# A change to a kernel

A Trainium2 kernel in raw Bass. Each change is traced through the code before it is run; then its result is given, and at the end why.

## The inputs

From the reference program:

~~~python
kernel_name = 'mk_recurrent_d2_jaxref_r8_f7e1cc'
~~~

The reference program's inputs, by name, type and shape:

~~~text
L0_attn_x: float32 [4, 256, 256]
L0_attn_Wq: float32 [256, 256]
L0_attn_Wk: float32 [256, 256]
L0_attn_Wv: float32 [256, 256]
L0_attn_Wo: float32 [256, 256]
L0_ffn_router_weight: float32 [16, 256]
L0_ffn_router_bias: float32 [16]
L0_ffn_gate_up_proj: float32 [16, 256, 512]
L0_ffn_gate_up_proj_bias: float32 [16, 512]
L0_ffn_down_proj: float32 [16, 256, 256]
L0_ffn_down_proj_bias: float32 [16, 256]
L1_attn_Wqk: float32 [256, 256]
L1_attn_bqk: float32 [256]
L1_attn_Wv: float32 [256, 256]
L1_attn_bv: float32 [256]
L1_attn_Wu: float32 [256, 256]
L1_attn_bu: float32 [256]
L1_attn_Wo: float32 [256, 256]
L1_attn_bo: float32 [256]
L1_attn_ln_g: float32 [256]
L1_attn_ln_b: float32 [256]
L1_ffn_router_w: float32 [256, 32]
L1_ffn_w_gate: float32 [32, 256, 96]
L1_ffn_w_up: float32 [32, 256, 96]
L1_ffn_w_down: float32 [32, 96, 256]
L1_ffn_ws_gate: float32 [256, 512]
L1_ffn_ws_up: float32 [256, 512]
L1_ffn_ws_down: float32 [512, 256]
~~~

## The kernel

This version passes the check below. Parts that the changes do not touch are left out, as marked.

~~~python
import concourse.bass as bass
from concourse import mybir
from contextlib import ExitStack
P = 128
D = 256
KD = D // P
TOK = 1024
NTT = TOK // P
TOPK = 4
HEADS, DH = 16, 16
BATCH, SEQ = 4, 256
HALF = 8
# ... lines 13 to 21 left out
NT0, NT1 = tiles_needed(E0), tiles_needed(E1)
C_ID, C_IOTA, C_TOK, C_MASK, C_TRI, C_BD, C_COS, C_SIN, C_PMOD, C_END = (
# ... lines 24 to 45 left out
def build_program(nc, x, consts, wqkv0, wo0, wr0, rb0, gub0, dnb0, gu0, dn0,
# ... lines 47 to 50 left out
    with ctx:
# ... lines 52 to 56 left out
        ys_dram = [nc.dram_tensor(f"sorted_rows{n}", (nt * P, D), f32, kind="Internal").ap()
                   for n, nt in ((0, NT0), (1, NT1))]
        cst = sb("cst", [P, C_END])
        ident = cst[:, C_ID:C_ID + P]
        iota = cst[:, C_IOTA:C_IOTA + P]
        tokid = cst[:, C_TOK:C_TOK + NTT]
        bdiag = cst[:, C_BD:C_BD + P]
# ... lines 64 to 69 left out
        big = sb("experts", [P, E0 * KD * 2 * F0 + E0 * KD * D])
# ... lines 71 to 76 left out
        wsdn_sb = big[:, off:off + 4 * D].rearrange("p (k n) -> p k n", k=4)
        off += 4 * D
        wo1_sb = big[:, off:off + KD * D].rearrange("p (k n) -> p k n", k=KD)
        off += KD * D
        lng_sb, bo1_sb = big[:, off:off + D], big[:, off + D:off + 2 * D]
        assert off + 2 * D <= GU0
        wqkv_sb = sb("wqkv", [P, KD, 3 * D])
        wo0_sb = sb("wo0", [P, KD, D])
        b768_sb = sb("b768", [P, 3 * D])
        lnb_sb = sb("lnb", [P, D])
        wr0_sb = sb("wr0", [P, KD, E0])
        wr1_sb = sb("wr1", [P, KD, E1])
# ... lines 89 to 91 left out
        xr = sb("xr", [P, NTT, D])
        xn = sb("xn", [P, NTT, D])
        att = sb("att", [P, 8192])
        til = sb("til", [P, 5120])
        qk_raw = att[:, 0:4096].rearrange("p (t n) -> p t n", t=NTT)
        v_rows = att[:, 4096:6144].rearrange("p (t n) -> p t n", t=NTT)
        xnT0 = att[:, 6144:8192].rearrange("p (k t) -> p k t", k=KD)
        parts = [a.rearrange("p (t w h n) -> p t w h n", t=2, w=2, h=HALF) for a in (att[:, 6144:8192], til[:, 0:2048])]
        ost = xn[:, 6:7, :].rearrange("p o (t n) -> p (o t) n", t=2)
        q1r, v1r, u1r = (att[:, 2048 * n:2048 * (n + 1)].rearrange("p (t n) -> p t n", t=NTT)
# ... lines 102 to 107 stand in the diff
        gbuf = til[:, 1536:2048].rearrange("p (s n) -> p s n", s=2)
        ubuf = til[:, 2048:2560].rearrange("p (s n) -> p s n", s=2)
        sig = til[:, 2560:3072].rearrange("p (s n) -> p s n", s=2)
        hbuf = til[:, 3072:3584].rearrange("p (s n) -> p s n", s=2)
        hT = til[:, 3584:4096].rearrange("p (s k t) -> p s k t", s=2, k=KD)
        ybuf = til[:, 4096:5120].rearrange("p (s n) -> p s n", s=4)
        pr = til[:, 2048:2816].rearrange("p (s n) -> p s n", s=2)
        prT = til[:, 2816:3584].rearrange("p (s n) -> p s n", s=2)
        otb = til[:, 3584:4096]
        oTs = xn[:, 4:6, :]
# ... lines 118 to 124 stand in the diff
        fsig = til[:, 4096:4608].rearrange("p (s n) -> p s n", s=2)
        rou = sb("rou", [P, 3584])
        oh = rou[:, 0:512].bitcast(bf16)
        sl4 = rou[:, 512:1536]
        amat = rou[:, 1536:2560].rearrange("p (s k n) -> p s k n", s=2, k=TOPK)
        bmat = rou[:, 2560:3584].rearrange("p (s k n) -> p s k n", s=2, k=TOPK)
        cg = rou[:, 0:2048].rearrange("p (s k n) -> p s k n", s=2, k=TOPK)
        csum0 = til[:, 4096:4608]
        csum = rou[:, 2048:2560]
        vst = rou[:, 2048:3072].rearrange("p (s t h d) -> p s t h d", s=2, t=2, h=HALF)
# ... lines 135 to 144 stand in the diff
        rstd = sb("rstd", [P, NTT])
        lgt = sb("lgt", [P, NTT * E1])
        top = sb("top", [P, NTT, 8])
        topi = sb("topi", [P, NTT, 8], u32)
# ... lines 149 to 163 left out
        gidx = sb("gidx", [P, NT1], u32)
# ... lines 165 to 173 left out
        ps = ctx.enter_context(nc.psum_tensor("ps", [P, 8, 512], f32))
        psf = ps[:, :, :].rearrange("p b n -> p (b n)")
        s_cst, s_x, s_wr, s_bias, s_wqkv, s_w0, s_w1, s_wqvu1, s_small1, s_tab1 = map(sem, (
# ... lines 177 to 184 left out
        class Layer:
            def __init__(self, n):
# ... lines 187 to 193 left out
                self.xn_stored = sem(f"xn_stored{n}")
# ... lines 195 to 197 left out
                self.qkv_read = sem(f"projected_read{n}")
# ... lines 199 to 220 left out
                self.y_stored = [sem(f"weighted_stored{n}_{j}") for j in range(4)]
                self.icol4 = sem(f"index_rows{n}")
                self.cg_full = [sem(f"four_rows{n}_{j}") for j in range(2)]
                self.cg_read = sem(f"four_rows_read{n}")
                self.f_ready = sem(f"expert_sum_ready{n}")
                self.fsig_ready = sem(f"expert_sum_sigmoid{n}")
                self.g_done = sem(f"block_rows_ready{n}")
        L = [Layer(0), Layer(1)]
        (s_rope, s_hl, s_hi, s_vst, s_vz, s_stkT, s_stk, s_sc, s_mx, s_exp, s_pT, s_pTr, s_pv, s_otr, s_oa, s_rec, s_on,
         s_oT, s_oTr, s_wo, s_s, s_fp, s_f, s_fe, s_sil) = map(sem, (
            "rope_done", "parts_ready", "high_parts_ready", "v_columns_ready", "v_zeros_ready", "stack_turned",
            "stack_ready", "scores_done", "min_ready", "probs_ready", "probsT_done", "probsT_ready", "half_attended",
            "attnT_read", "attn_turned_back", "recip_ready", "attn_ready", "attnT_done", "attnT_ready",
# ... lines 234 to 240 stand in the diff
            "shared_up_done", "shared_sig", "shared_ready", "shared_down_done"))
        def ge(eng, s, v):
            if not isinstance(v, int) or v > 0:
                eng.wait_ge(s, v)
        def run_steps(eng, total, body, first, rounds, stages):
            def step(u, g):
                for lag, every, work in stages:
                    v = u - lag
                    if v % every or (g is None and not 0 <= v < total):
                        continue
                    count = body // every
                    if g is None:
                        work(v // every, v // every % count)
                    else:
                        assert 0 <= v and v + body * (rounds - 1) < total
                        work(g * count + v // every, v // every % count)
            lags = [lag for lag, _, _ in stages]
            for u in range(min(lags), first):
                step(u, None)
            with eng.Fori(0, rounds) as g:
                for c in range(body):
# ... lines 262 to 269 stand in the diff
        @block.sync
        def _(sp):
            sp.dma_start(xr[:, :, :], x.rearrange("(t p) d -> p t d", p=P)).then_inc(s_x, 16)
            sp.dma_start(cst[:, :], consts).then_inc(s_cst, 16)
# ... lines 274 to 280 left out
            sp.dma_start(wr1_sb[:, :, :], wr1).then_inc(s_small1, 16)
            sp.dma_start(b768_sb[:, :], b768.partition_broadcast(P)).then_inc(s_small1, 16)
            sp.dma_start(lnb_sb[:, :], lnrow[1:2, :].partition_broadcast(P)).then_inc(s_small1, 16)
            def store_xn(s):
                for i in range(NTT):
                    sp.wait_ge(s.xn_ready, i + 1)
                    sp.dma_start(xn_dram[s.n][i * P:(i + 1) * P, :], xn[:, i, :]).then_inc(s.xn_stored, 16)
            def store_tiles(s):
                rows = ys_dram[s.n].rearrange("(t p) d -> t p d", p=P)
                with sp.Fori(0, s.NT // 4) as g:
                    for j in range(4):
                        t = g * 4 + j
                        sp.wait_ge(s.y_ready, t + 1)
                        sp.dma_start(rows[t], ybuf[:, j, :]).then_inc(s.y_stored[j], 16)
# ... lines 295 to 305 left out
            sp.dma_start(wsdn_sb, wsdn).then_inc(s_tab1, 16)
            sp.dma_start(wo1_sb, wo1).then_inc(s_tab1, 16)
            sp.dma_start(lng_sb, lnrow[0:1, :].partition_broadcast(P)).then_inc(s_tab1, 16)
            sp.dma_start(bo1_sb, bo1.partition_broadcast(P)).then_inc(s_tab1, 16)
            store_xn(L[1])
            store_tiles(L[1])
            for i in range(NTT):
                sp.wait_ge(L[1].g_done, i + 1)
                sp.dma_start(out[i * P:(i + 1) * P, :], xr[:, i, :]).then_inc(s_out, 16)
            sp.wait_ge(s_out, 16 * NTT)
        @block.gpsimd
        def _(po):
            chain = [0]
            def link(ins):
                chain[0] += 1
                ins.then_inc(s_pool, 1)
                po.wait_ge(s_pool, chain[0])
# ... lines 323 to 326 left out
            def gather_tiles(s):
                ge(po, s.xn_stored, 16 * NTT)
                po.wait_ge(s.idx_ready, 1)
                def one(t, j):
                    if not isinstance(t, int) or t >= 4:
                        po.wait_ge(s.xgT_done, t - 3)
                    po.tensor_copy(idxs[:, j:j + 1], gidx[:, bass.ds(t, 1)]).then_inc(s.icol, 1)
# ... lines 334 to 343 left out
                if s.n == 0:
                    po.memset(vst[:, :, :, :, DH:DH + 1], 1.0).then_inc(s_vz, 1)
                    po.memset(vst[:, :, :, :, DH + 1:], 0.0).then_inc(s_vz, 1)
                    po.wait_ge(s.qkv_read, 2 * NTT)
# ... lines 348 to 353 left out
                with po.Fori(0, s.NT // 4 - 1 - 2 * mixed) as g:
                    four(g + 1 + 2 * mixed)
            def rotate(i, tt, n):
                ct, st = (cst[:, c + 2 * DH * tt:c + 2 * DH * (tt + 1)].rearrange("p (w d) -> p w d", w=2) for c in (C_COS, C_SIN))
                raw = qk_raw[:, bass.ds(i, 1), :].rearrange("p o (w h d) -> p (o w) h d", w=2, d=DH)
                half = DH // 2
                def wide(a, lo, hi):
                    return a[:, :, lo:hi].unsqueeze(2).broadcast_to([P, 2, HEADS, hi - lo])
                po.tensor_tensor(rtmp[:, :, :, 0:half], raw[:, :, :, half:DH], wide(st, 0, half), ALU.mult).then_inc(s_rst, 1)
                po.tensor_tensor(rtmp[:, :, :, half:DH], raw[:, :, :, 0:half], wide(st, half, DH), ALU.mult).then_inc(s_rst, 1)
                po.wait_ge(s_rst, n * 3 + 2)
                here()
                po.tensor_tensor(raw, raw, wide(ct, 0, DH), ALU.mult).then_inc(s_rst, 1)
                po.wait_ge(s_rst, n * 3 + 3)
                here()
                po.tensor_tensor(raw, raw, rtmp[:, :, :, :], ALU.add).then_inc(s_rope, 1)
# ... lines 370 to 377 stand in the diff
                for k in range(TOPK):
                    po.indirect_dma_start(cg[:, j, k, :], None, ys_dram[s.n],
                                          bass.IndirectOffsetOnAxis(ap=idx4[:, j, k:k + 1], axis=0))\
                      .then_inc(s.cg_full[j], 16)
            def tiles_stored(s):
                for j in range(4):
                    po.wait_ge(s.y_stored[j], 16 * (s.NT // 4))
# ... lines 385 to 387 left out
            for full, part, n in ((gub_f, gub_bf, 2 * F0), (dnb_f, dnb_bf, D)):
                for j in range(3):
                    rows = slice(32 * j, 32 * j + E0)
                    for m in range(j):
                        link(po.tensor_copy(bsp[rows, 0:n], full[rows, :]))
                        link(po.tensor_tensor(full[rows, :], full[rows, :], bsp[rows, 0:n], ALU.subtract))
                    link(po.tensor_copy(part[rows, :], full[rows, :]))
            po.engine_nop().then_inc(s_bsp, 1)
# ... lines 396 to 401 left out
            def split(b, j):
# ... lines 403 to 420 left out
                for tt in range(2):
                    for w in range(2):
                        ins = po.tensor_tensor(places(tt, w, 1).bitcast(f32r), twice(raw[tt][:, w, :, :]),
                                               places(tt, w, 0), ALU.subtract)
                ins.then_inc(s_hl, 1)
            def values(b, j):
# ... lines 427 to 429 left out
                po.tensor_tensor(vst[:, j, :, :, 0:DH], v_rows[:, bass.ds(b * 2, 2), HALF * DH * j:HALF * DH * (j + 1)]
                                 .rearrange("p t (h d) -> p t h d", d=DH), one([P, 2, HALF, DH]), ALU.mult).then_inc(s_vst, 1)
            def fetch(b, j):
                po.tensor_copy(idx4[:, j, :], slotu[0][:, bass.ds(b * 2 * TOPK + j * TOPK, TOPK)]).then_inc(L[0].icol4, 1)
                po.wait_ge(L[0].icol4, b * 2 + j + 1)
                here()
                for k in range(TOPK):
                    po.indirect_dma_start(cg[:, j, k, :], None, ys_dram[0],
                                          bass.IndirectOffsetOnAxis(ap=idx4[:, j, k:k + 1], axis=0))                      .then_inc(L[0].cg_full[j], 16)
            def total(b, j):
                if j == 0 and not (isinstance(b, int) and b == 0):
                    po.wait_ge(s_sil, b)
                po.wait_ge(L[0].cg_full[j], b * 64 + 64)
                here()
                po.tensor_tensor(csum0.rearrange("p (k n) -> p k n", k=2), cg[:, j, 0:2, :], cg[:, j, 2:4, :], ALU.add)                  .then_inc(s_fp, 1)
                po.wait_ge(s_fp, b * 2 + j + 1)
                here()
                po.tensor_tensor(fsum[:, j, :], csum0[:, 0:D], csum0[:, D:2 * D], ALU.add).then_inc(s_f, 1)
# ... lines 448 to 454 left out
            with po.Fori(0, BATCH - 1) as b:
# ... lines 456 to 463 left out
            b = BATCH - 1
            fetch(b, 0)
            fetch(b, 1)
            values(b, 1)
            total(b, 0)
            total(b, 1)
# ... lines 470 to 476 stand in the diff
            for c in range(4):
                e = slice(c * 4, c * 4 + 4)
                ac.dma_start(gu0_sb.rearrange("p (e n) -> p e n", e=E0)[:, e, :], gu0[:, e, :]).then_inc(s_w0, 16)
                ac.dma_start(dn0_sb.rearrange("p (e n) -> p e n", e=E0)[:, e, :], dn0[:, e, :]).then_inc(s_w0, 16)
            def norm_and_turn(s):
                ac.wait_ge(s.ve_ready, 1)
                ac.activation(sd[:, :], sd[:, :], ACT.Sqrt).then_inc(s.sd_ready, 1)
                for i in range(NTT):
                    ac.wait_ge(s.xT_done, i + 1)
                    ac.activation(s.xnT[:, :, i * P:(i + 1) * P],
                                  ps[:, i % 2, 0:D].rearrange("p (k t) -> p k t", k=KD), ACT.Copy)\
                      .then_inc(s.xnT_ready, 1)
            def top_exp(s):
                ac.wait_ge(s.wexp_in, 1)
                ac.activation(wraw[:, :, :], wraw[:, :, :], ACT.Exp).then_inc(s.wexp_out, 1)
            def tiles(s):
                ac.wait_ge(s.idx_ready, 1)
                def turn(t, j):
                    ac.wait_ge(s.xgT_done, t + 1)
                    if not isinstance(t, int) or t >= 2:
                        ac.wait_ge(s.gu_done, t - 1)
                    ac.activation(xgT[:, j % 2, :, :], ps[:, j % 2, 0:D].rearrange("p (k t) -> p k t", k=KD), ACT.Copy)\
                      .then_inc(s.xgT_ready, 1)
                def gate(t, j):
                    if s.n == 0:
                        ac.wait_ge(s.g_ready, t + 1)
                        ac.activation(sig[:, j % 2, 0:s.F], gbuf[:, j % 2, :], ACT.Sigmoid, scale=ALPHA)\
                          .then_inc(s.sig_ready, 1)
                    else:
                        ac.wait_ge(s.gu_done, t + 1)
                        if not isinstance(t, int) or t >= 2:
                            ac.wait_ge(s.h_ready, t - 1)
                        ac.activation(sig[:, j % 2, 0:s.F], ps[:, 2 + j % 2, 0:s.F], ACT.Sigmoid)\
                          .then_inc(s.sig_ready, 1)
                def weigh(t, j):
                    ac.wait_ge(s.y_done, t + 1)
                    if not isinstance(t, int) or t >= 4:
# ... lines 514 to 520 stand in the diff
                b0 = 4 + 2 * (i % 2)
                ac.activation(qk_raw[:, i, :], ps[:, b0, :], ACT.Copy).then_inc(L[0].qkv_read, 1)
                ac.activation(v_rows[:, i, :], ps[:, b0 + 1, 0:D], ACT.Copy).then_inc(L[0].qkv_read, 1)
# ... lines 524 to 528 left out
            def stack(n, j):
                ac.wait_ge(s_stkT, n + 1)
                ac.activation(stk[:, j % 2, :, :].bitcast(f32r), ps[:, 0, :].rearrange("p (w t) -> p w t", w=2), ACT.Copy)                  .then_inc(s_stk, 1)
            def probs(h, j):
                ac.wait_ge(s_mx, h * 2 + 2)
                if not isinstance(h, int) or h >= 2:
                    ac.wait_ge(s_pT, h - 1)
                for tt, cols in ((0, slice(0, P)), (1, slice(P, 3 * P))):
                    ins = ac.activation(pr[:, j % 2, cols], ps[:, 1 + j % 2, cols], ACT.Exp,
                                        bias=mxs[:, j % 4, tt:tt + 1], scale=-1.0)
                ins.then_inc(s_exp, 1)
            def turned0(n, j):
                ac.wait_ge(s_oT, n + 1)
                ac.activation(oTs[:, j, :], ps[:, 7, 0:SEQ], ACT.Copy).then_inc(s_oTr, 1)
# ... lines 543 to 547 left out
            def qvu1(i):
                ac.wait_ge(L[1].qkv_done, i + 1)
                b0 = 4 + 2 * (i % 2)
                ac.activation(att[:, 0:6144].rearrange("p (w t n) -> p w t n", w=3, t=NTT)[:, :, i, :],
                              psf[:, b0 * 512:b0 * 512 + 3 * D].rearrange("p (w n) -> p w n", w=3), ACT.Copy)\
                  .then_inc(L[1].qkv_read, 1)
            qvu1(0)
            top_exp(L[1])
# ... lines 556 to 599 stand in the diff
            before = [pe.alloc_register(f"expert_before{j}") for j in range(4)]
            def turn_and_route(s):
                pe.wait_ge(s_cst, 16)
                pe.wait_ge(s_wr if s.n == 0 else s_small1, 32 if s.n == 0 else 48)
                for i in range(NTT + 1):
                    if i < NTT:
# ... lines 606 to 608 left out
                        for k in range(KD):
                            mm = pe.transpose(ps[:, i % 2, k * P:(k + 1) * P], xn[:, i, k * P:(k + 1) * P], ident)
                        mm.then_inc(s.xT_done, 1)
                    if i >= 1:
                        pe.wait_ge(s.xnT_ready, i)
                        for k in range(KD):
                            mm = pe.matmul(ps[:, 2, (i - 1) * s.E:i * s.E], s.xnT[:, k, (i - 1) * P:i * P],
                                           s.wr[:, k, :], start=(k == 0), stop=(k == KD - 1))
                mm.then_inc(s.logits_done, 1)
            def project(s, i):
# ... lines 619 to 623 left out
                if i >= 2:
                    pe.wait_ge(s.qkv_read, (i - 1) * (2 if s.n == 0 else 1))
# ... lines 626 to 650 left out
            def tiles(s):
                pe.wait_ge(s.idx_ready, 1)
                pe.wait_ge(s.qkv_read, NTT * (2 if s.n == 0 else 1))
# ... lines 654 to 660 left out
                def experts(g, j):
# ... lines 662 to 665 left out
                def turn(t, j):
# ... lines 667 to 672 left out
                def up(t, j):
# ... lines 674 to 681 left out
                    for k in range(KD):
                        mm = pe.matmul(ps[:, b0, 0:w], xgT[:, j % 2, k, :], gu[:, bass.ds(e * (KD * w) + k * w, w)],
                                       start=(s.n == 1 and k == 0), stop=(k == KD - 1))
                    mm.then_inc(s.gu_done, 1)
                def turn_h(t, j):
                    pe.wait_ge(s.h_ready, t + 1)
                    if not isinstance(t, int) or t >= 2:
                        pe.wait_ge(s.hT_ready, t - 1)
                    for k in range(s.KF):
                        mm = pe.transpose(ps[0:s.FP, 4 + j % 2, k * P:(k + 1) * P], hbuf[:, j % 2, k * s.FP:(k + 1) * s.FP], ident)
                    mm.then_inc(s.hT_done, 1)
                def down(t, j):
                    e = pe.snap((now if j == 0 else before)[j], min_val=0, max_val=s.E - 1)
                    if not isinstance(t, int) or t >= 2:
                        pe.wait_ge(s.y_ready, t - 1)
                    if s.n == 0:
                        pe.matmul(ps[:, 6 + j % 2, 0:D], selc[:, bass.ds(t, 1)].broadcast_to([96, P]), dnb_bf[:, :],
                                  start=True, stop=False)
                    pe.wait_ge(s.hT_ready, t + 1)
                    for k in range(s.KF):
                        mm = pe.matmul(ps[:, 6 + j % 2, 0:D], hT[0:s.FP, j % 2, k, :],
# ... lines 703 to 709 stand in the diff
            rank(L[0])
            for i in range(2, 5):
                project(L[0], i)
# ... lines 713 to 722 left out
            def turn_stack(n, j):
                if not isinstance(n, int) or n >= 1:
                    pe.wait_ge(s_stk, n)
                half, h = j // 4, 2 * (j % 4)
                for tt in range(2):
                    q, k = (parts[half][:, tt, w, h:h + 2, :].rearrange("p h n -> p (h n)") for w in range(2))
# ... lines 729 to 733 left out
            def scores(h, j):
# ... lines 735 to 737 left out
                rows = slice(64 * (j % 2), 64 * (j % 2) + 64)
# ... lines 739 to 774 left out
            def project0(b, j):
                pe.wait_ge(s_oTr, b * 2 + 2)
                for tt in range(2):
                    for k in range(KD):
                        mm = pe.matmul(ps[:, 7, tt * D:(tt + 1) * D], oTs[:, k, tt * P:(tt + 1) * P], wo0_sb[:, k, :],
                                       start=(k == 0), stop=(k == KD - 1))
# ... lines 781 to 784 left out
            pe.wait_ge(s_s, BATCH)
# ... lines 786 to 791 left out
            for i in range(NTT):
                place(L[1], i)
                if i in (1, 3, 5):
# ... lines 795 to 802 stand in the diff
                        pe.wait_ge(s_shr, n - 1)
# ... lines 804 to 864 stand in the diff
        def _(ve):
            chain = [0]
            def link(ins):
                chain[0] += 1
                ins.then_inc(s_dve, 1)
                ve.wait_ge(s_dve, chain[0])
            def normalise(s):
                for i in range(NTT):
                    if s.n == 0 or i == 0:
                        pass
                    ins = ve.bn_stats(bnst[:, i, :], xr[:, i, :])
                link(ins)
                for i in range(NTT):
                    ins = ve.bn_aggr(mv[:, i, :], bnst[:, i, :])
                link(ins)
                ve.tensor_scalar(sd[:, :], mv[:, :, 1], EPS, None, ALU.add).then_inc(s.ve_ready, 1)
# ... lines 881 to 885 left out
            def route(s):
                E, NT = s.E, s.NT
# ... lines 888 to 896 left out
                for i in range(NTT):
                    ins = ve.max(top[:, i, :], lg[:, i, :])
# ... lines 899 to 901 left out
                for i in range(NTT):
                    ins = ve.max_index(topi[:, i, :], top[:, i, :], lg[:, i, :])
# ... lines 904 to 909 left out
                with nc.allow_low_precision("zeros and ones: a token's four experts differ"):
                    ve.tensor_reduce(mcnt[:, 0:NTT * E].rearrange("p (t e) -> p t e", e=E), ohv.rearrange("p t k e -> p t e k"),
                                     AX.X, ALU.add).then_inc(s.m_ready, 1)
# ... lines 913 to 932 left out
                for i in range(NTT):
# ... lines 934 to 942 left out
                    ve.tensor_scalar(bm[:, :, 0:NT], bm[:, :, 0:NT], tokid[:, i:i + 1], None, ALU.mult).then_inc(s.ab_ready, 1)
# ... lines 944 to 956 left out
                ve.tensor_copy(wtile[:, 0:NT], ps[:, 2, NT:2 * NT]).then_inc(s.idx_ready, 1)
            def tiles(s):
                F = s.F
                def gate(t, j):
                    ve.wait_ge(s.gu_done, t + 1)
                    g, u = ps[:, 2 + j % 2, 0:F], ps[:, 2 + j % 2, F:2 * F]
                    if s.n == 0:
# ... lines 964 to 966 left out
                        ve.scalar_tensor_tensor(out=ubuf[:, j % 2, :], in0=ubuf[:, j % 2, :], scalar=1.0, in1=gbuf[:, j % 2, :],
                                                op0=ALU.add, op1=ALU.mult).then_inc(s.h1_ready, 1)
                        ve.wait_ge(s.h1_ready, t + 1)
                        ve.wait_ge(s.sig_ready, t + 1)
                    else:
                        ve.wait_ge(s.sig_ready, t + 1)
                        ve.tensor_tensor(gbuf[:, j % 2, 0:F], sig[:, j % 2, 0:F], g, ALU.mult).then_inc(s.h1_ready, 1)
                        ve.wait_ge(s.h1_ready, t + 1)
                    if not isinstance(t, int) or t >= 2:
                        ve.wait_ge(s.hT_done, t - 1)
                    if s.n == 0:
                        ve.tensor_tensor(hbuf[:, j % 2, :], ubuf[:, j % 2, :], sig[:, j % 2, :], ALU.mult).then_inc(s.h_ready, 1)
                    else:
                        ve.tensor_tensor(hbuf[:, j % 2, 0:F], gbuf[:, j % 2, 0:F], u, ALU.mult).then_inc(s.h_ready, 1)
                def turned(t, j):
                    ve.wait_ge(s.hT_done, t + 1)
                    if not isinstance(t, int) or t >= 2:
# ... lines 984 to 990 stand in the diff
            for dst, c in ((ident_bf, C_ID), (mask_bf, C_MASK), (tri_bf, C_TRI)):
                ve.tensor_copy(dst[:, :], cst[:, c:c + P]).then_inc(s_cbf, 1)
            ve.wait_ge(s_x, 16)
# ... lines 994 to 997 left out
            def smallest(h, j):
                ve.wait_ge(s_sc, h + 1)
                for tt, cols in ((0, slice(0, P)), (1, slice(P, 3 * P))):
                    ve.tensor_reduce(mxs[:, j % 4, tt:tt + 1], ps[:, 1 + j % 2, cols], AX.X, ALU.min).then_inc(s_mx, 1)
# ... lines 1002 to 1007 left out
            def scale_rows(n, j):
# ... lines 1009 to 1012 left out
                ve.tensor_tensor(ost.rearrange("p t (h d) -> p t h d", d=DH), o[:, :, :, 0:DH],
                                 rec[:, :, :].unsqueeze(3).broadcast_to([P, 2, HALF, DH]), ALU.mult).then_inc(s_on, 1)
            def gate0(b, j):
                ve.wait_ge(s_fe, b + 1)
                ve.scalar_tensor_tensor(out=fsil, in0=ftanh, scalar=1.0, in1=fsum, op0=ALU.add, op1=ALU.mult).then_inc(s_sil, 1)
            def residual(b, j):
                ve.wait_ge(s_sil, b + 1)
                ve.wait_ge(s_wo, b + 1)
                ve.scalar_tensor_tensor(out=fsil, in0=fsil, scalar=0.5, in1=ps[:, 7, :].rearrange("p (t n) -> p t n", t=2),
                                        op0=ALU.mult, op1=ALU.mult).then_inc(s_s, 1)
                ve.wait_ge(s_s, b + 1)
                rows = xr[:, bass.ds(b * 2, 2), :]
                ve.tensor_tensor(rows, rows, fsil, ALU.add).then_inc(s_x1, 1)
            run_heads(ve, [(-2, 1, smallest), (0, 1, probs_turned), (HALF, HALF, attended), (10, HALF, scale_rows),
                           (19, HEADS, gate0), (22, HEADS, residual)])
            ve.wait_ge(s_x1, BATCH)
# ... lines 1029 to 1107 stand in the diff
    from concourse.bass_utils import run_bass_kernel_spmd
    a = {k: np.asarray(v) for k, v in inputs.items()}
    def rows(w):
        return np.ascontiguousarray(w.reshape(-1, P, w.shape[-1]).transpose(1, 0, 2))
    def experts(w):
# ... lines 1113 to 1117 left out
    arrays = dict(
        x=a["L0_attn_x"].reshape(TOK, D),
        consts=constants(),
        wqkv0=rows(np.concatenate([a["L0_attn_Wq"].T, a["L0_attn_Wk"].T, a["L0_attn_Wv"].T], axis=1)),
        wo0=rows(a["L0_attn_Wo"].T),
        wr0=rows(a["L0_ffn_router_weight"].T),
# ... lines 1124 to 1146 left out
~~~

## The check

Each version is built for the chip and then run in the instruction-level simulator with its race detector on. The run must end, and the outputs must be finite and agree with the reference within bounds. A version can fail by a data race, a semaphore race, a deadlock, NaN or inf, wrong values, a read of memory that it has not written, or a refusal by the build. The simulator fills memory that was never written with NaN and refuses most reads of bytes that still belong to an earlier tile.

## Change 1, to the kernel above

~~~diff
--- before.py
+++ after.py
@@ -102,6 +102,8 @@
                          for n in range(3))
         kvb = til[:, 4608:5120].rearrange("p (s g n) -> p s g n", s=2, g=2)
         xnT1 = att[:, 6144:8192].rearrange("p (k t) -> p k t", k=KD)
+        rows1 = att[:, 0:6144].rearrange("p (w t n) -> p w t n", w=3, t=NTT)
+        rowsig = xn[:, 0:2, :]
         q1T = xn[:, :, :].rearrange("p t n -> p (t n)").rearrange("p (g t) -> p g t", g=2)
         xg = til[:, 0:1024].rearrange("p (s n) -> p s n", s=4)
         xgT = til[:, 1024:1536].rearrange("p (s k t) -> p s k t", s=2, k=KD)
@@ -118,7 +120,7 @@
         fsum = til[:, 4608:5120].rearrange("p (t n) -> p t n", t=2)
         ftanh = xn[:, 0:2, :]
         fsil = xn[:, 2:4, :]
-        shg = til[:, 0:2048].rearrange("p (m t) -> p m t", m=4)
+        shg = big[:, 6144:10240].rearrange("p (h m t) -> p h m t", h=2, m=4)
         shs = til[:, 2048:3072].rearrange("p (s t) -> p s t", s=2)
         a1T = til[:, 3072:3584].rearrange("p (s k t) -> p s k t", s=2, k=KD)
         fbuf = til[:, 3584:4096].rearrange("p (s n) -> p s n", s=2)
@@ -135,10 +137,9 @@
         cf = rou[:, 2560:3072].rearrange("p (s n) -> p s n", s=2)
         rtmp = rou[:, 3072:3584].rearrange("p (w h d) -> p w h d", w=2, d=DH)
         gub_f, dnb_f, bsp = til[0:96, 0:512], til[0:96, 512:768], til[0:96, 768:1024].bitcast(bf16)
-        sh1r = big[:, 0:2048].rearrange("p (t n) -> p t n", t=NTT)
+        f1r = big[:, 0:2048].rearrange("p (t n) -> p t n", t=NTT)
         a1r = big[:, 2048:4096].rearrange("p (t n) -> p t n", t=NTT)
-        s1r = big[:, 4096:6144].rearrange("p (t n) -> p t n", t=NTT)
-        rowtmp = big[:, 6144:10240].rearrange("p (w t n) -> p w t n", w=2, t=NTT)
+        qexp = big[:, 4096:6144].rearrange("p (t n) -> p t n", t=NTT)
         bnst = sb("bnst", [P, NTT, 6])
         mv = sb("mv", [P, NTT, 2])
         sd = sb("sd", [P, NTT])
@@ -234,7 +235,8 @@
             "wo_done", "s_read", "pair_sums", "expert_sum", "half_tanh", "gated"))
         s_x1 = sem("x1_ready")
         s_rst = sem("rope_steps")
-        s_shrow, s_bn1, s_a1n = map(sem, ("shared_rows_read", "stats1_ready", "a1_gated"))
+        s_bn1, s_a1n, s_rowm, s_qe, s_f1, s_gate1 = map(sem, (
+            "stats1_ready", "a1_gated", "rows_gated", "q_exp", "routed_sum", "gate1_ready"))
         s_z, s_e, s_row1, s_qT1, s_qT1r, s_kv, s_kvr, s_o1, s_ln1, s_sd1, s_a1, s_a1T, s_a1Tr, s_wo1, s_s1, s_shd, s_shsig, s_shr, s_sdn = map(sem, (
             "z_ready", "zfun_ready", "rows1_ready", "q1T_done", "q1T_ready", "kv_done", "kv_ready", "o1_done",
             "ln1_var", "ln1_sd", "a1_ready", "a1T_done", "a1T_ready", "wo1_done", "s1_ready",
@@ -262,8 +264,12 @@
                     step(first + c, g)
             for u in range(first + body * rounds, total + max(lags)):
                 step(u, None)
-        def run_tiles(eng, s, stages):
-            run_steps(eng, s.NT, 4, 8, s.NT // 4 - 2, [(n, 1, stage) for n, stage in enumerate(stages) if stage])
+        def run_tiles(eng, s, stages, rows=()):
+            def slot4(work):
+                return lambda t, j: work(t, j % 4)
+            body = 8 if s.n else 4
+            tile_stages = [(lag, every, slot4(work)) for lag, every, work in stages]
+            run_steps(eng, s.NT, body, 8, (s.NT - 8) // body, tile_stages + (list(rows) if s.n else []))
         def run_heads(eng, stages):
             run_steps(eng, BATCH * HEADS, HEADS, 12, BATCH - 1, stages)
         block = ctx.enter_context(nc.Block())
@@ -370,8 +376,6 @@
                 po.wait_ge(s_rope, n + 1)
                 here()
             def gather_back(s, i, j):
-                if not isinstance(i, int) or i >= 2:
-                    po.wait_ge(s.cg_read, i - 1)
                 po.tensor_copy(idx4[:, j, :], slotu[s.n][:, bass.ds(i * TOPK, TOPK)]).then_inc(s.icol4, 1)
                 po.wait_ge(s.icol4, i + 1)
                 here()
@@ -470,7 +474,14 @@
             gather_tiles(L[1])
             tiles_stored(L[1])
             for i in range(NTT):
-                gather_back(L[1], i, i % 2)
+                j = i % 2
+                gather_back(L[1], i, j)
+                po.wait_ge(L[1].cg_full[j], 64 * (i // 2 + 1))
+                po.tensor_tensor(csum.rearrange("p (k n) -> p k n", k=2), cg[:, j, 0:2, :], cg[:, j, 2:4, :], ALU.add)\
+                  .then_inc(L[1].cg_read, 1)
+                po.wait_ge(L[1].cg_read, i + 1)
+                po.tensor_tensor(f1r[:, i, :], csum[:, 0:D], csum[:, D:2 * D], ALU.add).then_inc(s_f1, 1)
+                po.wait_ge(s_f1, i + 1)
         @block.scalar
         def _(ac):
             ac.wait_ge(s_x, 16)
@@ -514,7 +525,15 @@
                         ac.wait_ge(s.y_stored[j], (t - j) * 4)
                     ac.activation(ybuf[:, j, :], ps[:, 6 + j % 2, 0:D], ACT.Copy, scale=wtile[:, bass.ds(t, 1)])\
                       .then_inc(s.y_ready, 1)
-                run_tiles(ac, s, (turn, gate, None, weigh))
+                def row_sigmoid(i, j):
+                    ac.wait_ge(s_z, i * 3 + 3)
+                    if not isinstance(i, int) or i >= 1:
+                        ac.wait_ge(s_rowm, i)
+                    ac.activation(rowsig, rows1[:, 1:3, bass.ds(i, 1), :].rearrange("p w o n -> p (w o) n"), ACT.Sigmoid)\
+                      .then_inc(s_e, 1)
+                if s.n == 1:
+                    ac.wait_ge(s.xn_stored, 16 * NTT)
+                run_tiles(ac, s, [(0, 1, turn), (1, 1, gate), (3, 1, weigh)], [(3, 8, row_sigmoid)])
             norm_and_turn(L[0])
             def qkv0(i):
                 ac.wait_ge(L[0].qkv_done, i + 1)
@@ -556,44 +575,40 @@
             for i in range(1, NTT):
                 qvu1(i)
             tiles(L[1])
-            ac.wait_ge(s_z, 1)
-            ac.activation(rowtmp[:, 0, :, :], v1r, ACT.Sigmoid).then_inc(s_e, 1)
-            ac.wait_ge(s_z, 2)
-            ac.activation(rowtmp[:, 1, :, :], u1r, ACT.Sigmoid).then_inc(s_e, 1)
+            ac.wait_ge(s_z, 3 * NTT)
+            for b in range(BATCH):
+                ac.activation(qexp[:, 2 * b:2 * b + 2, :], q1r[:, 2 * b:2 * b + 2, :], ACT.Exp).then_inc(s_qe, 1)
             def shared(h, m):
                 n = 4 * h + m
                 ac.wait_ge(s_shd, n + 1)
                 if n >= 2:
                     ac.wait_ge(s_shr, n - 1)
                 ac.activation(shs[:, n % 2, :], ps[:, n % 2, :], ACT.Sigmoid).then_inc(s_shsig, 1)
-            def shared_rows(h):
-                for i in range(4 * h, 4 * h + 4):
-                    ac.wait_ge(s_sdn, i + 1)
-                    ac.activation(sh1r[:, i, :], ps[:, 4 + i % 2, 0:D], ACT.Copy).then_inc(s_shrow, 1)
-            for h in range(2):
-                for m in range(4):
-                    shared(h, m)
-                shared_rows(h)
-            ac.wait_ge(s_z, 3)
-            ac.activation(rowtmp[:, 0, :, :], q1r, ACT.Exp).then_inc(s_e, 1)
-            for b in range(BATCH):
-                ac.wait_ge(s_qT1, b + 1)
-                ac.activation(q1T[:, :, b * SEQ:(b + 1) * SEQ], ps[:, b % 2, :].rearrange("p (g t) -> p g t", g=2), ACT.Copy)\
-                  .then_inc(s_qT1r, 1)
-                for i in (2 * b, 2 * b + 1):
-                    ac.wait_ge(s_o1, i + 1)
-                    ac.activation(a1r[:, i, :], ps[:, 2 + i % 2, 0:D], ACT.Copy).then_inc(s_a1, 1)
+            for m in range(4):
+                shared(0, m)
+            for b in range(BATCH + 1):
+                if b < BATCH:
+                    ac.wait_ge(s_qT1, b + 1)
+                    ac.activation(q1T[:, :, b * SEQ:(b + 1) * SEQ], ps[:, 4 + b % 2, :].rearrange("p (g t) -> p g t", g=2), ACT.Copy)\
+                      .then_inc(s_qT1r, 1)
+                if b >= 1:
+                    ac.wait_ge(s_o1, b)
+                    ac.activation(a1r[:, 2 * b - 2:2 * b, :], ps[:, 6 + (b - 1) % 2, :].rearrange("p (t n) -> p t n", t=2), ACT.Copy)\
+                      .then_inc(s_a1, 1)
             ac.wait_ge(s_ln1, 1)
             ac.activation(sd[:, :], sd[:, :], ACT.Sqrt).then_inc(s_sd1, 1)
+            for m in range(4):
+                shared(1, m)
             for i in range(NTT):
                 ac.wait_ge(s_a1T, i + 1)
                 if i >= 2:
                     ac.wait_ge(s_wo1, i - 1)
-                ac.activation(a1T[:, i % 2, :, :], ps[:, 4 + i % 2, 0:D].rearrange("p (k t) -> p k t", k=KD), ACT.Copy)\
+                ac.activation(a1T[:, i % 2, :, :], ps[:, 6 + i % 2, 0:D].rearrange("p (k t) -> p k t", k=KD), ACT.Copy)\
                   .then_inc(s_a1Tr, 1)
-            for i in range(NTT):
                 ac.wait_ge(L[1].f_ready, i + 1)
-                ac.activation(fsig[:, i % 2, :], fbuf[:, i % 2, :], ACT.Sigmoid).then_inc(L[1].fsig_ready, 1)
+                if i >= 2:
+                    ac.wait_ge(s_gate1, i - 1)
+                ac.activation(fsig[:, i % 2, :], f1r[:, i, :], ACT.Sigmoid).then_inc(L[1].fsig_ready, 1)
         @block.tensor
         def _(pe):
             now = [pe.alloc_register(f"expert_now{j}") for j in range(4)]
@@ -703,7 +718,7 @@
                                        dn[0:s.FP, bass.ds(e * (s.KF * D) + k * D, D)],
                                        start=(s.n == 1 and k == 0), stop=(k == s.KF - 1))
                     mm.then_inc(s.y_done, 1)
-                run_steps(pe, s.NT, 4, 8, s.NT // 4 - 2, [(0, 1, turn), (1, 1, up), (0, 4, experts), (2, 1, turn_h), (3, 1, down)])
+                run_tiles(pe, s, [(0, 1, turn), (1, 1, up), (0, 4, experts), (2, 1, turn_h), (3, 1, down)])
             turn_and_route(L[0])
             project(L[0], 0)
             project(L[0], 1)
@@ -795,8 +810,7 @@
                     project(L[1], 5 + i // 2)
             tiles(L[1])
             pe.wait_ge(L[1].y_ready, NT1)
-            for h in range(2):
-                toks = slice(h * 512, (h + 1) * 512)
+            def shared_up(h):
                 for m in range(4):
                     n = 4 * h + m
                     if n >= 2:
@@ -804,61 +818,64 @@
                     for w in range(2):
                         for k in range(KD):
                             mm = pe.matmul(ps[:, n % 2 + 2 * w, :], wsgu_sb[:, k, w * SH + m * P:w * SH + (m + 1) * P],
-                                           L[1].xnT[:, k, toks], start=(k == 0), stop=(k == KD - 1))
+                                           L[1].xnT[:, k, h * 512:(h + 1) * 512], start=(k == 0), stop=(k == KD - 1))
                     mm.then_inc(s_shd, 1)
-                pe.wait_ge(s_shr, 4 * h + 4)
-                for i in range(4 * h, 4 * h + 4):
-                    if i >= 2:
-                        pe.wait_ge(s_shrow, i - 1)
-                    for m in range(4):
-                        mm = pe.matmul(ps[:, 4 + i % 2, 0:D], shg[:, m, (i % 4) * P:(i % 4 + 1) * P], wsdn_sb[:, m, :],
-                                       start=(m == 0), stop=(m == 3))
-                    mm.then_inc(s_sdn, 1)
-            pe.wait_ge(s_row1, 2)
-            for b in range(BATCH):
+            def shared_down(i):
+                if i == 0 or i == 4:
+                    pe.wait_ge(s_shr, i + 4)
+                if i >= 2:
+                    pe.wait_ge(L[1].f_ready, i - 1)
+                for m in range(4):
+                    mm = pe.matmul(ps[:, 4 + i % 2, 0:D], shg[:, i // 4, m, (i % 4) * P:(i % 4 + 1) * P], wsdn_sb[:, m, :],
+                                   start=(m == 0), stop=(m == 3))
+                mm.then_inc(s_sdn, 1)
+            def keys_values(b):
+                pe.wait_ge(s_row1, b + 1)
+                if b >= 2:
+                    pe.wait_ge(s_qT1r, b - 1)
+                    pe.wait_ge(s_a1, b - 1)
+                    pe.wait_ge(s_bn1, b - 1)
                 for g in range(2):
                     for tt in range(2):
-                        i = 2 * b + tt
-                        mm = pe.transpose(ps[:, b % 2, g * SEQ + tt * P:g * SEQ + (tt + 1) * P], q1r[:, i, g * P:(g + 1) * P], ident) \
-                            if b < 2 or not (g == 0 and tt == 0) else None
-                        if mm is None:
-                            pe.wait_ge(s_qT1r, b - 1)
-                            mm = pe.transpose(ps[:, b % 2, 0:P], q1r[:, i, 0:P], ident)
+                        mm = pe.transpose(ps[:, 4 + b % 2, g * SEQ + tt * P:g * SEQ + (tt + 1) * P],
+                                          q1r[:, 2 * b + tt, g * P:(g + 1) * P], ident)
                 mm.then_inc(s_qT1, 1)
-                if b >= 2:
-                    pe.wait_ge(s_kvr, b - 1)
                 for g in range(2):
                     for tt in range(2):
                         i = 2 * b + tt
                         mm = pe.matmul(ps[:, 6 + b % 2, g * P:(g + 1) * P], q1r[:, i, g * P:(g + 1) * P], v1r[:, i, g * P:(g + 1) * P],
                                        start=(tt == 0), stop=(tt == 1))
                 mm.then_inc(s_kv, 1)
+            def queries(b):
                 pe.wait_ge(s_kvr, b + 1)
                 pe.wait_ge(s_qT1r, b + 1)
                 for tt in range(2):
-                    i = 2 * b + tt
-                    if i >= 2:
-                        pe.wait_ge(s_a1, i - 1)
-                        pe.wait_ge(s_bn1, i - 1)
                     for g in range(2):
-                        mm = pe.matmul(ps[:, 2 + i % 2, g * P:(g + 1) * P], q1T[:, g, i * P:(i + 1) * P], kvb[:, b % 2, g, :],
-                                       start=True, stop=True)
-                    mm.then_inc(s_o1, 1)
-            pe.wait_ge(s_shrow, NTT)
+                        mm = pe.matmul(ps[:, 6 + b % 2, tt * D + g * P:tt * D + (g + 1) * P],
+                                       q1T[:, g, b * SEQ + tt * P:b * SEQ + (tt + 1) * P], kvb[:, b % 2, g, :], start=True, stop=True)
+                mm.then_inc(s_o1, 1)
+            shared_up(0)
+            for b in range(BATCH + 1):
+                if b < BATCH:
+                    keys_values(b)
+                if b >= 1:
+                    queries(b - 1)
+            shared_up(1)
             for i in range(NTT + 1):
                 if i < NTT:
+                    shared_down(i)
                     pe.wait_ge(s_a1n, i + 1)
                     if i >= 2:
                         pe.wait_ge(s_a1Tr, i - 1)
                     for k in range(KD):
-                        mm = pe.transpose(ps[:, 4 + i % 2, k * P:(k + 1) * P], a1r[:, i, k * P:(k + 1) * P], ident)
+                        mm = pe.transpose(ps[:, 6 + i % 2, k * P:(k + 1) * P], a1r[:, i, k * P:(k + 1) * P], ident)
                     mm.then_inc(s_a1T, 1)
                 if i >= 1:
                     pe.wait_ge(s_a1Tr, i)
                     if i >= 3:
                         pe.wait_ge(s_s1, i - 2)
                     for k in range(KD):
-                        mm = pe.matmul(ps[:, 6 + (i - 1) % 2, 0:D], a1T[:, (i - 1) % 2, k, :], wo1_sb[:, k, :],
+                        mm = pe.matmul(ps[:, (i - 1) % 2, 0:D], a1T[:, (i - 1) % 2, k, :], wo1_sb[:, k, :],
                                        start=(k == 0), stop=(k == KD - 1))
                     mm.then_inc(s_wo1, 1)
         @block.vector
@@ -984,7 +1001,19 @@
                         ve.wait_ge(s.y_done, t - 1)
                     ve.tensor_copy(hT[0:s.FP, j % 2, 0:s.KF, :],
                                    ps[0:s.FP, 4 + j % 2, 0:s.KF * P].rearrange("p (k t) -> p k t", t=P)).then_inc(s.hT_ready, 1)
-                run_steps(ve, s.NT, 4, 8, s.NT // 4 - 2, [(3, 1, turned), (1, 1, gate)])
+                def row_bias(w):
+                    def work(i, j):
+                        row = rows1[:, w, bass.ds(i, 1), :].rearrange("p o n -> p (o n)")
+                        ve.tensor_tensor(row, row, b768_sb[:, w * D:(w + 1) * D], ALU.add).then_inc(s_z, 1)
+                    return work
+                def row_silu(i, j):
+                    ve.wait_ge(s_e, i + 1)
+                    vu = rows1[:, 1:3, bass.ds(i, 1), :].rearrange("p w o n -> p (w o) n")
+                    ve.tensor_tensor(vu, vu, rowsig, ALU.mult).then_inc(s_rowm, 1)
+                if s.n == 1:
+                    ve.wait_ge(s.qkv_read, NTT)
+                run_tiles(ve, s, [(3, 1, turned), (1, 1, gate)],
+                          [(0, 8, row_bias(0)), (1, 8, row_bias(1)), (2, 8, row_bias(2)), (5, 8, row_silu)])
             ve.memset(ones_bf[:, :], 1.0).then_inc(s_cbf, 1)
             link(ve.memset(ones_e[:, :], 1.0))
             ve.wait_ge(s_cst, 16)
@@ -1029,79 +1058,65 @@
             normalise(L[1])
             route(L[1])
             tiles(L[1])
-            def table(lo):
-                return b768_sb[:, lo:lo + D].unsqueeze(1).broadcast_to([P, NTT, D])
-            ve.wait_ge(L[1].qkv_read, NTT)
-            ve.wait_ge(s_small1, 48)
-            ve.tensor_tensor(v1r, v1r, table(D), ALU.add).then_inc(s_z, 1)
-            ve.tensor_tensor(u1r, u1r, table(2 * D), ALU.add).then_inc(s_z, 1)
-            ve.tensor_tensor(q1r, q1r, table(0), ALU.add).then_inc(s_z, 1)
-            ve.wait_ge(s_z, 3)
-            ve.wait_ge(s_e, 1)
-            ve.tensor_tensor(v1r, v1r, rowtmp[:, 0, :, :], ALU.mult).then_inc(s_row1, 1)
-            ve.wait_ge(s_e, 2)
-            link(ve.tensor_tensor(u1r, u1r, rowtmp[:, 1, :, :], ALU.mult))
+            for b in range(BATCH):
+                two = slice(2 * b, 2 * b + 2)
+                ve.wait_ge(s_qe, b + 1)
+                link(ve.tensor_scalar(qexp[:, two, :], qexp[:, two, :], 1.0, -1.0, ALU.min, ALU.add))
+                ve.scalar_tensor_tensor(out=q1r[:, two, :], in0=q1r[:, two, :], scalar=0.0, in1=qexp[:, two, :],
+                                        op0=ALU.max, op1=ALU.add).then_inc(s_row1, 1)
             def shared(h, m):
                 n = 4 * h + m
                 ve.wait_ge(s_shsig, n + 1)
-                if h == 1 and m == 0:
-                    ve.wait_ge(s_sdn, 4)
                 link(ve.tensor_tensor(shs[:, n % 2, :], shs[:, n % 2, :], ps[:, n % 2, :], ALU.mult))
-                ve.tensor_tensor(shg[:, m, :], shs[:, n % 2, :], ps[:, 2 + n % 2, :], ALU.mult).then_inc(s_shr, 1)
-            for h in range(2):
-                for m in range(4):
-                    shared(h, m)
-            ve.wait_ge(s_e, 3)
-            link(ve.tensor_scalar(rowtmp[:, 0, :, :], rowtmp[:, 0, :, :], 1.0, -1.0, ALU.min, ALU.add))
-            ve.scalar_tensor_tensor(out=q1r, in0=q1r, scalar=0.0, in1=rowtmp[:, 0, :, :], op0=ALU.max, op1=ALU.add)\
-              .then_inc(s_row1, 1)
-            def stats(i):
-                ve.wait_ge(s_o1, i + 1)
-                ve.wait_ge(s_a1, i + 1)
-                ve.bn_stats(bnst[:, i, :], ps[:, 2 + i % 2, 0:D]).then_inc(s_bn1, 1)
-            for j in (2, 3):
-                ve.wait_ge(L[1].y_stored[j], 4 * NT1)
-            for b in range(BATCH):
-                ve.wait_ge(s_kv, b + 1)
-                if b >= 2:
-                    ve.wait_ge(s_o1, 2 * b - 2)
-                ve.tensor_tensor(kvb[:, b % 2, :, :], ps[:, 6 + b % 2, 0:D].rearrange("p (g n) -> p g n", g=2),
-                                 bdiag.unsqueeze(1).broadcast_to([P, 2, P]), ALU.mult).then_inc(s_kvr, 1)
-                stats(2 * b)
-                stats(2 * b + 1)
-            ve.wait_ge(s_bn1, NTT)
+                ve.tensor_tensor(shg[:, h, m, :], shs[:, n % 2, :], ps[:, 2 + n % 2, :], ALU.mult).then_inc(s_shr, 1)
+            for m in range(4):
+                shared(0, m)
+            for b in range(BATCH + 1):
+                if b < BATCH:
+                    ve.wait_ge(s_kv, b + 1)
+                    if b >= 2:
+                        ve.wait_ge(s_o1, b - 1)
+                    ve.tensor_tensor(kvb[:, b % 2, :, :], ps[:, 6 + b % 2, 0:D].rearrange("p (g n) -> p g n", g=2),
+                                     bdiag.unsqueeze(1).broadcast_to([P, 2, P]), ALU.mult).then_inc(s_kvr, 1)
+                if b >= 1:
+                    ve.wait_ge(s_a1, b)
+                    for tt in range(2):
+                        ins = ve.bn_stats(bnst[:, 2 * b - 2 + tt, :], a1r[:, 2 * b - 2 + tt, :])
+                    ins.then_inc(s_bn1, 1)
+            ve.wait_ge(s_bn1, BATCH)
             for i in range(NTT):
                 ins = ve.bn_aggr(mv[:, i, :], bnst[:, i, :])
             link(ins)
             ve.tensor_scalar(sd[:, :], mv[:, :, 1], EPS, None, ALU.add).then_inc(s_ln1, 1)
             ve.wait_ge(s_sd1, 1)
             link(ve.reciprocal(rstd[:, :], sd[:, :]))
-            for i in range(NTT):
+            def norm_gate(i):
                 link(ve.tensor_scalar(a1r[:, i, :], a1r[:, i, :], mv[:, i, 0:1], rstd[:, i:i + 1], ALU.subtract, ALU.mult))
                 link(ve.tensor_tensor(a1r[:, i, :], a1r[:, i, :], lng_sb, ALU.mult))
                 link(ve.tensor_tensor(a1r[:, i, :], a1r[:, i, :], lnb_sb[:, :], ALU.add))
                 ve.tensor_tensor(a1r[:, i, :], a1r[:, i, :], u1r[:, i, :], ALU.mult).then_inc(s_a1n, 1)
+            for m in range(4):
+                norm_gate(m)
+                shared(1, m)
+            for i in range(NTT + 2):
+                if i < NTT:
+                    ve.wait_ge(s_sdn, i + 1)
+                    ve.wait_ge(s_f1, i + 1)
+                    ve.tensor_tensor(f1r[:, i, :], f1r[:, i, :], ps[:, 4 + i % 2, 0:D], ALU.add).then_inc(L[1].f_ready, 1)
+                if i + 4 < NTT:
+                    norm_gate(i + 4)
+                if 1 <= i <= NTT:
+                    ve.wait_ge(L[1].fsig_ready, i)
+                    ve.tensor_tensor(f1r[:, i - 1, :], f1r[:, i - 1, :], fsig[:, (i - 1) % 2, :], ALU.mult).then_inc(s_gate1, 1)
                 if i >= 2:
-                    ve.wait_ge(s_wo1, i - 1)
-                    ve.tensor_tensor(s1r[:, i - 2, :], ps[:, 6 + i % 2, 0:D], bo1_sb, ALU.add).then_inc(s_s1, 1)
-            for i in (NTT - 2, NTT - 1):
-                ve.wait_ge(s_wo1, i + 1)
-                ve.tensor_tensor(s1r[:, i, :], ps[:, 6 + i % 2, 0:D], bo1_sb, ALU.add).then_inc(s_s1, 1)
-            ve.wait_ge(s_s1, NTT)
-            ve.wait_ge(s_shrow, NTT)
-            for i in range(NTT):
-                j = i % 2
-                ve.wait_ge(L[1].cg_full[j], 64 * (i // 2 + 1))
-                ve.tensor_tensor(csum.rearrange("p (k n) -> p k n", k=2), cg[:, j, 0:2, :], cg[:, j, 2:4, :], ALU.add)\
-                  .then_inc(L[1].cg_read, 1)
-                ve.wait_ge(L[1].cg_read, i + 1)
-                link(ve.tensor_tensor(fbuf[:, j, :], csum[:, 0:D], csum[:, D:2 * D], ALU.add))
-                link(ve.tensor_tensor(fbuf[:, j, :], fbuf[:, j, :], sh1r[:, i, :], ALU.add, ))
-                ve.engine_nop().then_inc(L[1].f_ready, 1)
-                link(ve.tensor_tensor(s1r[:, i, :], s1r[:, i, :], fbuf[:, j, :], ALU.mult))
-                ve.wait_ge(L[1].fsig_ready, i + 1)
-                link(ve.tensor_tensor(s1r[:, i, :], s1r[:, i, :], fsig[:, j, :], ALU.mult))
-                ve.tensor_tensor(xr[:, i, :], xr[:, i, :], s1r[:, i, :], ALU.add).then_inc(L[1].g_done, 1)
+                    q = i - 2
+                    row = fbuf[:, q % 2, :]
+                    ve.wait_ge(s_wo1, q + 1)
+                    ve.wait_ge(s_gate1, q + 1)
+                    ve.tensor_tensor(row, ps[:, q % 2, 0:D], bo1_sb, ALU.add).then_inc(s_s1, 1)
+                    ve.wait_ge(s_s1, q + 1)
+                    link(ve.tensor_tensor(row, row, f1r[:, q, :], ALU.mult))
+                    ve.tensor_tensor(xr[:, q, :], xr[:, q, :], row, ALU.add).then_inc(L[1].g_done, 1)
 def kernel(**inputs):
     import numpy as np
     import concourse.bacc as bacc
~~~

### Trace

1. The hunks, in order.
 - Views: `rows1` is att[0:6144] as (w, t, n). `rowsig` is xn[:, 0:2]. `shg` moves from til[0:2048] to big[6144:10240]. `f1r`, `qexp` name big[0:2048] and big[4096:6144]. `rowtmp`, `s1r`, `sh1r` go.
 - Semaphores: `s_rowm`, `s_qe`, `s_f1`, `s_gate1` are new; `s_shrow` goes.
 - `run_tiles`: body 8 for layer 1, with optional row stages.
 - Pool: sums the four gathered rows into `csum`, then `f1r`.
 - ACT: `row_sigmoid` inside the tiles, batched `qexp`, new order of shared, attention and final stages.
 - PE: attention in banks 4 to 7, shared up in 0 to 3, shared down in 4/5, a1 transposes in 6/7, wo1 in 0/1.
 - DVE: row bias and silu inside the tiles. The tail is reordered, and the waits on `s_small1` and `L[1].y_stored[2]`, `[3]` are gone.

2. Loop schedule. For layer 1, `first` is 8, body 8, rounds `(NT-8)//8`. A stage with lag 2 and every 8 fires in the prologue at u=2 with i=0. In the loop, c=2 gives v=8, so work(g+1). In the epilogue v=NT fails `v < total`. The row count is NT1/8. NT1's definition is left out, so eight rows rest on NT1=64. Tile slots are `j % 4` of v%8, which equals t%4, so `y_stored[j], (t - j) * 4` keeps its meaning. `experts` now receives j of 0 or 1; its body is left out.

3. Can the row stages deadlock? Row i: DVE adds biases at u=8i, 8i+1, 8i+2. ACT waits `s_z, i * 3 + 3` at u=8i+3, after weigh(8i). That weigh needs DVE turned(8i) at u=8i+3, which no row wait precedes. DVE silu at u=8i+5 waits `s_e, i + 1`; DVE gate(8i+4) already needed an ACT sigmoid issued after `row_sigmoid`. For i=7, `s_rowm` 7 comes from silu(6) at u=53, before ACT's u=59. No cycle.

4. Is `rowsig` free? ACT waits `s.xn_stored, 16 * NTT`, and has waited every `xT_done` in `norm_and_turn`. Rewriting is held by `s_rowm`. It closes. The bias reads `b768_sb` without the removed `s_small1` wait, but PE's `turn_and_route` waits it at 48 before the logits that DVE's `route` consumes. The `qkv_read` wait stands before the tiles. It closes too.

5. The Pool sums. `po.wait_ge(L[1].cg_full[j], 64 * (i // 2 + 1))` covers four DMAs of 16 each. `cg_read` is waited between the two adds, and `s_f1` before the next fetch reuses cg or csum. The operands are SBUF only, which is legal for Pool (the Trainium skill, GPSIMD Engine Reference, forbids only PSUM). `f1r` is written after `tiles_stored(L[1])`, so the expert reads of that part of `big` are over.

6. Attention loop. Iteration 0: `keys_values(0)` fills banks 4 and 6. Iteration 1: banks 5 and 7, then `queries(0)` overwrites bank 6 after `s_kvr` 1. Iteration 2 waits `s_qT1r` 1, `s_a1` 1 and `s_bn1` 1, all met by iteration 0 and 1 work on ACT and DVE. Last: `queries(3)` waits `s_kvr` 4. `kvb[b % 2]` reuse waits `s_o1, b - 1`, its reader. Each accumulation group finishes before the next start in its bank. This closes for PSUM.

7. Who owned `kvb` before? `kvb` is til[4608:5120]; `ybuf` is til[4096:5120] in four slots of 256, so `kvb` is exactly ybuf slots 2 and 3. SP reads them: `sp.dma_start(rows[t], ybuf[:, j, :]).then_inc(s.y_stored[j], 16)`. Is the last store of each slot finished when DVE writes `kvb[:, 0]`? The old `ve.wait_ge(L[1].y_stored[j], 4 * NT1)` for j in (2, 3) is deleted.
 With NT1=64 the full count is 256. ACT's weigh at t=63 waits only (63-3)*4 = 240, the fifteenth store; for t=62 likewise. PE waits `L[1].y_ready, NT1`, which ACT raises before the final stores read. The DVE write at b=0 waits `s_kv` 1, from PE, whose waits are `s_row1`, `s_shr` and `y_ready`. None descends from the last `y_stored`.
 Only Pool waits the full count, in `tiles_stored`, and DVE first meets Pool at `s_f1`, after the whole attention loop. Slots 2 and 3 of the final group are read by DMA while nothing orders the DVE write. Elapsed work in between is likely long, but it is not an order. This is a data race on every schedule in the ordering sense.

8. Does `fsig`, til[4096:4608], have the same problem? ACT writes it after `L[1].f_ready`, which DVE raises after `s_f1`, which Pool raises after `tiles_stored`. That one closes.

9. Shared part, first half. n=0..3 use banks 0/2, 1/3. `s_shr, n - 1` protects reuse, and shs is protected by the same wait on ACT. `shg[:, h, m]` has separate halves. shared_down(0) waits 4, shared_down(4) waits 8. Correct for `shg`.

10. Does the wo1 product meet the shared reads in banks 0/1? `shared_up(1)` ends with n=6 in banks 0/2 and n=7 in 1/3; the last PE wait there is `s_shr` 6, so n=0..5 are read. At i=1 PE runs shared_down(1) without an `s_shr` wait, waits `s_a1n` 2, then `s_a1Tr` 1, and writes `ps[:, 0, 0:D]`. ACT raises `s_a1Tr` after all its sigmoids, so ACT's reads of bank 0 are over.
 DVE's are not: its order is norm_gate(0), shared(1,0), norm_gate(1), shared(1,1), norm_gate(2), shared(1,2). `s_a1n` 2 comes from norm_gate(1), before shared(1,2) reads `ps[:, 0, :]` in `link(ve.tensor_tensor(shs..., ps[:, n % 2, :], ALU.mult))`. `s_shr` 8 is awaited only at i=4. So PE's wo1(0) and DVE's read of bank 0 for n=6 are unordered. At i=2, `s_a1n` 3 likewise precedes shared(1,3), so wo1(1) in bank 1 is unordered with n=7.
 The Trainium skill's PSUM page says two engines on one bank and quadrant at once collide, and no arbitration exists.

11. Remaining tail. DVE i=2 waits `s_sdn` 3 (PE needs `f_ready` 1), `fsig_ready` 2 and `s_wo1` 1, each from earlier iterations. PE i=3 waits `s_s1` 1 from DVE's q=0. ACT i=2 waits `s_gate1` 1. No cycle appears. `fbuf` and `xr` updates are ordered by `s_s1` and `link`.

12. Weighing. Steps 7 and 10 each leave a write unordered against a read. The ybuf slots versus `kvb` come first; the bank 0/1 overlap follows and could also give wrong values. Neither depends on an unseen line in the reworked tail. The forecast is a data race reported by the detector, with the late bank overlap as a second instance.

Verdict before the run: it fails with a data race (chance of passing: 4 in 100).

### Result

The version failed with a data race.

~~~text
RaceCondition: Single-core race (core 0)
WRITE(til) without proper synchronization with prior op READ(til) that updates weighted_stored1_2 to 256, but this WRITE only waited on weighted_stored1_2 >= 240. The prior op is SDMA packets on HWDGE queue of SP (qSPDynamicHW) engines 0,1,2,3,4,5,6,7,8,9,10,11,12,13,14,15 (#163 on engine 0).
Prior Instruction I-202 :  SP DMACopy out=[dt.float32@sorted_rows1_set:R[SP_tmp_200][[256, 128], [1, 256]], R64[SP_bcreg1_lo:SP_bcreg1_hi]] in=[dt.float32@til_set+4608:[[5120, 128], [1, 256]], R64[SP_bcreg1_lo:SP_bcreg1_hi]] queue=qSPDynamicHW mode=Copy oob_is_err=True cce_op=AluOpType.bypass single_packet=False ant_dge_precooked=True  update:S[weighted_stored1_2]+=16
Current Instruction I-5335 : DVE TensorTensor wait:S[kv_done]>=1 out=[dt.float32@til_set+4608:[[5120, 128], [1, 256]]] in=[dt.float32@ps_set+3072:[[4096, 128], [1, 256]], dt.float32@cst_set+520:[[777, 128], [0, 2], [1, 128]]] op=AluOpType.mult  update:S[kv_ready]++1
~~~

## Trying a fix

Step 7 found it: I-5335 writes `kvb` at til+4608, `ybuf` slot 2, on `kv_done` 1, while I-202's last read raises `weighted_stored1_2` to 256 and only 240 is guaranteed. Slot 3 shares it. Step 10's unordered `wo1` writes in banks 0/1 are mended too.

~~~diff
--- before.py
+++ after.py
@@ -873,4 +873,6 @@
                 if i >= 1:
                     pe.wait_ge(s_a1Tr, i)
+                    if i <= 2:
+                        pe.wait_ge(s_shr, i + 6)
                     if i >= 3:
                         pe.wait_ge(s_s1, i - 2)
@@ -1074,4 +1076,7 @@
             for b in range(BATCH + 1):
                 if b < BATCH:
+                    if b == 0:
+                        for j in (2, 3):
+                            ve.wait_ge(L[1].y_stored[j], 4 * NT1)
                     ve.wait_ge(s_kv, b + 1)
                     if b >= 2:
~~~

The full counts on both slots order the stores before either half of `kvb` is written. Counts 7 and 8 of `s_shr` free banks 0 and 1 before `wo1` writes them. Neither wait can block: SP's stores need only `y_ready`, and DVE reaches `shared(1, 3)` before it needs any `s_sdn`. What remains is a fault the early stop hid, such as the unseen `experts` body with its new slot argument or the unseen `here` around the Pool sums. Chance of passing: 77 in 100.

The patched version passed the check.

The run confirms that the patched version passes; it was not run on a chip. The patch cures the fault. "Step 10's unordered `wo1` writes in banks 0/1" holds for bank 0 only: `shared_down(2)` waits `f_ready` 1, raised after `shared(1, 3)`, so count 8 at i = 2 is redundant. The bank wait was not tested alone. Given up: the first `kvb` write no longer overlaps the final slot-2 and slot-3 stores.

## Why change 1 failed

The deciding rule comes from the Trainium skill's DMA page: only the full completion increment shows that a DMA has finished. The deleted `for j in (2, 3):` loop around `ve.wait_ge(L[1].y_stored[j], 4 * NT1)` held these bytes to that rule before the change. A chip is exposed too: a late store could write `kvb` values into `sorted_rows1`. The work in between does not order it; this was not run on a chip.

The trace in hindsight. Step 7 decided it; the message confirms its 240, 256 and slot 2, and so the NT1 = 64 that step 2 assumed, since `tiles_needed` and `E1` are left out.

Step 10 is half false: "wo1(1) in bank 1 is unordered with n=7". At i = 2 PE first runs `shared_down(2)`, whose `L[1].f_ready` wait already follows DVE's read of bank 1, which `link` waits.

Its other half stands in the code: wo1(0) needs only `s_a1n` 2 and `s_a1Tr` 1, both possible before DVE's n = 6 read of bank 0. The failing run stopped earlier, so its result does not show it. The patched version closes it with `s_shr` 7 at i = 1, and its pass does not prove that wait necessary.

Two clauses are inexact, though no cycle follows. Step 3's "which no row wait precedes" holds only for the waits of row i: from i = 1 on, `row_silu(i - 1)` has waited `s_e` before, which ACT raises at u = 8i - 5. Step 11's "each from earlier iterations" fails for `s_sdn` 3, which PE raises in its own i = 2, after `f_ready` 1.

To carry over. When a wait on a DMA store's completion is deleted, list every buffer overlaid on the stored bytes and check that each first write still follows the full count; the slot-reuse wait in the loop stops one store short.
